# A change to a kernel

A Trainium2 kernel in raw Bass. Each change is traced through the code before it is run; then its result is given, and at the end why.

## The inputs

The reference program's inputs, by name, type and shape:

~~~text
x: float32 [8, 256, 256]
ctx_1024: float32 [8, 256, 256]
mask_BxSxS2_ik1: int32 [8, 256, 256]
L0_xattn_Wq: float32 [256, 256]
L0_xattn_bq: float32 [256]
L0_xattn_Wk: float32 [256, 256]
L0_xattn_bk: float32 [256]
L0_xattn_Wv: float32 [256, 256]
L0_xattn_bv: float32 [256]
L0_xattn_Wo: float32 [256, 256]
L0_xattn_bo: float32 [256]
L0_ffn_router_W: float32 [256, 8]
L0_ffn_router_b: float32 [8]
L0_ffn_W1: float32 [8, 256, 1024]
L0_ffn_b1: float32 [8, 1024]
L0_ffn_W2: float32 [8, 1024, 256]
L0_ffn_b2: float32 [8, 256]
L1_xattn_w_q: float32 [1024, 256]
L1_xattn_w_k: float32 [1024, 256]
L1_xattn_w_v: float32 [1024, 256]
L1_xattn_w_o: float32 [256, 1024]
L1_ffn_gate_w: float32 [8, 256]
L1_ffn_w1: float32 [8, 1024, 256]
L1_ffn_w2: float32 [8, 256, 1024]
L1_ffn_w3: float32 [8, 1024, 256]
L2_ffn_CB: float32 [256, 256]
L2_ffn_SCB: float32 [256]
L2_ffn_bias: float32 [256]
L3_xattn_Wq: float32 [256, 256]
L3_xattn_bq: float32 [256]
L3_xattn_Wk: float32 [256, 256]
L3_xattn_bk: float32 [256]
L3_xattn_Wv: float32 [256, 256]
L3_xattn_bv: float32 [256]
L3_ffn_w1: float32 [1024, 256]
L3_ffn_conv_w: float32 [1024, 1, 3]
L3_ffn_conv_b: float32 [1024]
L3_ffn_w2: float32 [256, 1024]
~~~

## The kernel

This version passes the check below. Parts that the changes do not touch are left out, as marked.

~~~python
from contextlib import ExitStack, contextmanager
import concourse.bass as bass
from concourse import mybir
F32 = mybir.dt.float32
F32R = mybir.dt.float32r
BF16 = mybir.dt.bfloat16
I32 = mybir.dt.int32
U32 = mybir.dt.uint32
ALU = mybir.AluOpType
ACT = mybir.ActivationFunctionType
AX = mybir.AxisListType
P = 128
B, S, D = 8, 256, 256
DK = D // P
TT = B * S // P
TB = S // P
# ... lines 17 to 23 left out
class Stages:
    def __init__(self, nc):
        self.nc, self.ours, self.cleared = nc, [], []
    def for_indirect(self, name):
        return self.nc.alloc_semaphore(name=name)
# ... lines 29 to 40 left out
def attention0(nc, top, x, xt, io, consts, router, load_consts, make_consts):
# ... lines 42 to 44 left out
    HALF, ROWS = P // 2, 3 * D0
    AHEAD = U + 1
# ... lines 47 to 49 left out
    with top.stage() as ctx:
# ... lines 51 to 69 left out
        xn0, xn1 = sb("xn0", [P, TB, D]), sb("xn1", [P, TB, D])
# ... lines 71 to 73 left out
        ps = ctx.enter_context(nc.psum_tensor("a0_ps", [P, 8, 512], F32))
        O = ps[:, OB:OB + 2, :].rearrange("p a (c n) -> p (a c) n", c=2)
        (q_in, k_in, v_in, out_in, ctx_in0, ctx_in1, mask_in, set_done, ones_set, q_proj, k_proj, v_proj, q_high, k_high, q_low, k_low,
         q_stacked, v_out, neg_ready, s_ready, max_done, mt_ready, mhi_done, mlo_done, mrow_landed, st_ready,
         exp_done, pv_done, o_out, sums_ready, l_ready, recip_done, wide_done, norm_done, wo_ready, resid_done,
         x_in0, x_in1, half_set, parts_done, stats0, stats1, root_chain, root0, root1, norm0, norm1, turned0, turned1,
         out0, out1, routed, logits_out, stored, ident_in, consts_in, consts_made) = (
             top.semaphore("a0_" + n) for n in (
                 "q_in", "k_in", "v_in", "out_in", "ctx_in0", "ctx_in1", "mask_in", "set_done", "ones_set", "q_proj", "k_proj", "v_proj",
                 "q_high", "k_high", "q_low", "k_low", "q_stacked", "v_out", "neg_ready", "s_ready", "max_done",
                 "mt_ready", "mhi_done", "mlo_done", "mrow_landed", "st_ready", "exp_done", "pv_done", "o_out",
                 "sums_ready", "l_ready", "recip_done", "wide_done", "norm_done", "wo_ready", "resid_done",
                 "x_in0", "x_in1", "half_set", "parts_done", "stats0", "stats1", "root_chain", "root0", "root1", "norm0", "norm1",
                 "turned0", "turned1", "out0", "out1", "routed", "logits_out", "stored", "ident_in", "consts_in", "consts_made"))
# ... lines 88 to 90 left out
        def is_batch(b):
            return 0 <= b < B
        def is_unit(m):
            return 0 <= m < B * U
        def bank(m):
            return ST if m < AHEAD and m % 2 else SC
        def to_stack(engine, w, n, b):
            for t, which in enumerate(PARTS[w]):
                if which == n:
                    for j in range(DK):
                        engine.dma_start((qs, ks)[w][j * HALF + t * D0:j * HALF + (t + 1) * D0, b % 3, :, :].bitcast(F32),
                                         part[:, n, w, j, :].bitcast(F32)).then_inc((q_stacked, k_stacked)[w], 16)
        steps = range(-3 * U, B * U + U + 5)
        @block.sync
        def _(sp):
            def load_ctx(b):
                sp.wait_ge(v_proj, b - 1)
                sp.dma_start(ctxT[:, b % 2, :, :], io["ctxT"][b].rearrange("(k p) s -> p k s", p=P)
                             ).then_inc(ctx_in[b % 2], 16)
            def load_mask(b):
                if b >= 1:
                    sp.wait_ge(neg_ready, b)
                sp.dma_start(mask[:, :, :], io["mask"][b].rearrange("(t p) s -> p t s", p=P)).then_inc(mask_in, 16)
                sp.dma_start(maskT[:, :, :], io["maskT"][b].rearrange("(t p) s -> p t s", p=P)).then_inc(mask_in, 16)
            def stack(b):
                if b >= 3:
                    sp.wait_ge(st_ready, (b - 2) * U)
                sp.wait_ge(q_high, b + 1)
                to_stack(sp, 0, 0, b)
                sp.wait_ge(q_low, b + 1)
                to_stack(sp, 0, 1, b)
                if b >= 1:
                    sp.wait_ge(k_high, b + 1)
                    to_stack(sp, 1, 0, b)
                    sp.wait_ge(k_low, b + 1)
                    to_stack(sp, 1, 1, b)
            def shift_rows(b):
                sp.wait_ge(mlo_done, b + 1)
                for n in range(2):
                    for j in range(2):
                        row = j * HALF + ROWS + n
                        sp.dma_start(qs[row:row + 1, b % 3, :, :].bitcast(F32), mpart[j * U:(j + 1) * U, n, :].bitcast(F32)
                                     ).then_inc(mrow_landed, 16)
            def load_x(b):
                if b >= 2:
                    sp.wait_ge(x_in[b % 2], 16 * (b // 2))
                sp.dma_start(x[:, b * TB:(b + 1) * TB, :], io["x"][b].rearrange("(t p) d -> p t d", p=P)).then_inc(x_in[b % 2], 16)
            def store(b):
                sp.wait_ge(norm1, TB * (b + 1))
                sp.dma_start(xs.rearrange("(n p) d -> p n d", p=P)[:, b * TB:(b + 1) * TB, :], xn1[:, :, :]
                             ).then_inc(stored, 16)
            load_x(0)
            sp.dma_start(consts["ident"][:, :], io["ident"]).then_inc(ident_in, 16)
            load_mask(0)
            load_x(1)
            sp.dma_start(wv[:, :, :], io["a0_wv"].rearrange("k p n -> p k n")).then_inc(v_in, 16)
            sp.dma_start(bv[:, :], io["a0_bv"]).then_inc(v_in, 16)
            sp.dma_start(wo[:, :, :], io["a0_wo"].rearrange("k p n -> p k n")).then_inc(out_in, 16)
            for i in range(-2, B + 2):
                if is_batch(i + 2):
# ... lines 151 to 157 stand in the diff
                if i == 0:
                    load_consts(sp, consts_in)
                if is_batch(i - 2):
# ... lines 161 to 166 stand in the diff
            def project(w, which, src, done):
                for c in range(DK):
                    for k in range(DK):
                        mm = pe.matmul(ps[:, MB + which, c * S:(c + 1) * S], w[:, k, c * P:(c + 1) * P], src[k],
                                       start=(k == 0), stop=(k == DK - 1))
                mm.then_inc(done, 1)
            def queries(b):
                if b == 0:
                    pe.wait_ge(q_in, 16)
                pe.wait_ge(out0, b + 1)
                if b >= 4:
                    pe.wait_ge(resid_done, b - 3)
                project(wq, 0, [xt[:, k, b * S:(b + 1) * S] for k in range(DK)], q_proj)
            def keys(b):
                if b == 0:
                    pe.wait_ge(k_in, 16 * 2)
                pe.wait_ge(ctx_in[b % 2], 16 * (b // 2 + 1))
                if b >= 1:
                    pe.wait_ge(v_out, b)
                project(wk, 1, [ctxT[:, b % 2, k, :] for k in range(DK)], k_proj)
            def values(b):
                pe.wait_ge(k_low, b + 1)
                if b == 0:
                    pe.wait_ge(v_in, 16 * 2)
                if b >= 3:
                    pe.wait_ge(norm_done, 2 * (b - 2))
                for t in range(TB):
                    for k in range(DK):
                        mm = pe.matmul(ps[:, MB + 1, t * S:(t + 1) * S], ctxT[:, b % 2, k, t * P:(t + 1) * P], wv[:, k, :],
# ... lines 196 to 205 stand in the diff
                        r = slice(j * HALF, j * HALF + rows)
                        mm = pe.matmul(ps[:, first + j, t * S:(t + 1) * S], left[r, b % 3, u, t * P:(t + 1) * P],
                                       right[r, b % 3, u, :], start=opens and t == 0, stop=True, skip_group_check=True)
# ... lines 209 to 219 stand in the diff
                    if k >= 1:
                        pe.wait_ge(exp_done, k)
                    if k == 0:
# ... lines 223 to 228 stand in the diff
                    pairs(bank(m), qs, ks, ROWS, m // U, m % U, True).then_inc(s_ready, 1)
                if is_unit(k):
                    if k % U == 0:
                        pe.wait_ge(mrow_landed, (k // U + 1) * 64)
                    pairs(ST, ks, qs, ROWS + 2, k // U, k % U, False).then_inc(st_ready, 1)
            def turn_maxima(b):
                pe.wait_ge(max_done, b * U + U)
                if b >= 1:
                    pe.wait_ge(o_out, 2 * (b - 1) + 1)
                for t in range(TB):
                    mm = pe.transpose(ps[0:H, OB, t * P:(t + 1) * P], top_s[:, t, :, :].rearrange("p j u -> p (j u)"),
                                      consts["ident"][:, :])
                mm.then_inc(mt_ready, 1)
            def weigh(b, n):
                pe.wait_ge(exp_done, b * U + (2 * n + 2))
                if n == 0:
                    pe.wait_ge(v_out, b + 1)
                    pe.wait_ge(mlo_done, b + 1)
                    if b == 0:
                        pe.wait_ge(ones_set, 2)
                    else:
                        pe.wait_ge(recip_done, b)
                if n == NG // 2 and b >= 1:
                    pe.wait_ge(o_out, 2 * b)
                if n == NG // 2:
                    pe.wait_ge(out0, min(b + 4, B))
                    if b >= 2:
                        pe.wait_ge(logits_out, b - 1)
                for t in range(TB):
                    for g in range(G):
                        mm = pe.matmul(O[W * g:W * (g + 1), n, :], V[:, b % 3, t, G * n + g, :],
                                       pT[:, n % 2, g, t, :], start=(t == 0), stop=(t == TB - 1))
                mm.then_inc(pv_done, 1)
            def turn_sums(b):
                if b + 1 < B:
                    pe.wait_ge(mlo_done, b + 2)
                pe.wait_ge(o_out, b * 2 + 2)
                for n in range(NG):
                    for t in range(TB):
                        c = (n % 2 * TB + t) * P
                        mm = pe.transpose(ps[:, OB + n // 2, c:c + P], oraw[:, n, t * P:(t + 1) * P],
                                          consts["ident"][:, :])
                mm.then_inc(sums_ready, 1)
            def spread_sums(b):
                made = min(b + 4, B)
                pe.wait_ge(wide_done, b + 1)
                pe.wait_ge(q_low, made)
                pe.wait_ge(k_low, made)
                if b + 3 >= B:
                    pe.wait_ge(v_out, B)
                for c in range(2):
                    for n in range(2):
                        for t in range(TB):
                            g0 = ((2 * c + n) * TB + t) * G
                            mm = pe.transpose(ps[:, MB + c, (n * TB + t) * P:(n * TB + t + 1) * P],
                                              wide[:, g0:g0 + G, :].rearrange("p g w -> p (g w)"),
                                              consts["ident"][:, :])
                    mm.then_inc(l_ready, 1)
            def output(b, t):
                if b == 0 and t == 0:
                    pe.wait_ge(out_in, 16)
                if t == 0:
                    pe.wait_ge(norm_done, b * 2 + 2)
                for n in range(NG):
                    mm = pe.matmul(ps[:, MB, t * S:(t + 1) * S], onorm[:, n, t * P:(t + 1) * P], wo[:, n, :],
                                   start=(n == 0), stop=(n == NG - 1))
                if t == TB - 1:
                    mm.then_inc(wo_ready, 1)
            def turn_rows(b, xn, normed, done):
                for t in range(TB):
                    pe.wait_ge(normed, TB * b + t + 1)
                    for n in range(DK):
                        mm = pe.transpose(ps[:, OB + 1, n * S + t * P:n * S + (t + 1) * P], xn[:, t, n * P:(n + 1) * P],
                                          consts["ident"][:, :])
                mm.then_inc(done, 1)
            def route(b):
                pe.wait_ge(out1, b + 1)
                for t in range(TB):
                    for n in range(DK):
                        row = b * S + t * P
# ... lines 309 to 314 stand in the diff
                if u == 0 and is_batch(i + 2):
                    queries(i + 2)
                if u == 0 and is_batch(i - 1):
# ... lines 318 to 324 stand in the diff
                        pe.wait_ge(recip_done, i)
                    if i >= 3:
                        pe.wait_ge(logits_out, i - 2)
# ... lines 328 to 347 stand in the diff
                    values(i + 2)
                if u == 7 and is_batch(i):
                    weigh(i, NG - 1)
        @block.gpsimd
        def _(pool):
            pool.memset(half[:, :], -0.5).then_inc(half_set, 1)
            pool.memset(ks[:, :, :, :].bitcast(F32), 1.0).then_inc(set_done, 1)
            pool.wait_ge(half_set, 1)
            def widen(b):
                pool.wait_ge(recip_done, b + 1)
                if b >= 1:
                    pool.wait_ge(l_ready, b * 2)
                pool.tensor_copy(wide[:, :, :], recip[:, :].unsqueeze(2).to_broadcast([P, NG * TB * G, W])
                                 ).then_inc(wide_done, 1)
            step = chained(pool, root_chain)
            def root(b, mv, stats_done, rstd, normed, done):
                pool.wait_ge(stats_done, b + 1)
                if b >= 1:
                    pool.wait_ge(normed, TB * b)
                step(pool.tensor_scalar(ve[:, :], mv[:, :, 1], 1.0, EPS, ALU.mult, ALU.add))
                step(pool.tensor_tensor(guess[:, :], ve[:, :], half[:, :], ALU.pow))
                step(pool.tensor_tensor(square[:, :], guess[:, :], guess[:, :], ALU.mult))
                step(pool.tensor_tensor(ve[:, :], square[:, :], ve[:, :], ALU.mult))
                step(pool.tensor_scalar(ve[:, :], ve[:, :], -0.5, 1.5, ALU.mult, ALU.add))
                pool.tensor_tensor(rstd[:, :], guess[:, :], ve[:, :], ALU.mult).then_inc(done, 1)
                pool.wait_ge(done, b + 1)
            for i in range(-3, B + 2):
                if is_batch(i + 3):
                    root(i + 3, mv0, stats0, rstd0, norm0, root0)
                if is_batch(i - 1):
                    widen(i - 1)
                if is_batch(i - 1):
                    root(i - 1, mv1, stats1, rstd1, norm1, root1)
        @block.scalar
        def _(act):
            act.dma_start(wk[:, :, :], io["a0_wk"].rearrange("k p n -> p k n")).then_inc(k_in, 16)
            act.dma_start(ctxT[:, 0, :, :], io["ctxT"][0].rearrange("(k p) s -> p k s", p=P)).then_inc(ctx_in[0], 16)
            act.dma_start(bqk[:, :, :], io["a0_bqk"]).then_inc(k_in, 16)
            act.dma_start(wq[:, :, :], io["a0_wq"].rearrange("k p n -> p k n")).then_inc(q_in, 16)
            act.dma_start(ctxT[:, 1, :, :], io["ctxT"][1].rearrange("(k p) s -> p k s", p=P)).then_inc(ctx_in[1], 16)
            def first_keys():
                act.wait_ge(set_done, 1)
                act.wait_ge(k_high, 1)
                to_stack(act, 1, 0, 0)
                act.wait_ge(k_low, 1)
                to_stack(act, 1, 1, 0)
            def rows_turned(b, ready, done):
                act.wait_ge(ready, b + 1)
                act.activation(xt[:, :, b * S:(b + 1) * S], ps[:, OB + 1, :].rearrange("p (k s) -> p k s", k=DK), ACT.Copy
                               ).then_inc(done, 1)
            def keep_logits(b):
                act.wait_ge(routed, b + 1)
                act.activation(logits[:, b * TB:(b + 1) * TB, :],
                               ps[:, OB + 1, 0:TB * E].rearrange("p (t e) -> p t e", t=TB), ACT.Copy).then_inc(logits_out, 1)
            def high(b, n, proj, done):
                act.wait_ge(proj, b + 1)
                if b >= 1:
                    act.wait_ge((q_stacked, k_stacked)[n], b * LAND)
                for c in range(DK):
                    a = act.activation(part[:, 0, n, c, :], ps[:, MB + n, c * S:(c + 1) * S], ACT.Identity,
                                       bias=bqk[:, n, c:c + 1])
                a.then_inc(done, 1)
            def exps(k):
                b, u = k // U, k % U
                act.wait_ge(st_ready, k + 1)
                if k >= 4:
                    act.wait_ge(pv_done, k // 2 - 1)
                act.activation(pT[:, u // 2 % 2, 2 * (u % 2):2 * (u % 2) + 2, :, :].rearrange("p j t n -> p j (t n)"),
                               ps[:, ST:ST + 2, :], ACT.Exp, scale=float(D0) ** -0.5).then_inc(exp_done, 1)
            def split_maxima(b):
                act.wait_ge(mt_ready, b + 1)
                if b >= 1:
                    act.wait_ge(mrow_landed, b * 64)
                act.mul(mpart[:, 0, :], ps[0:H, OB, 0:S], -1.0).then_inc(mhi_done, 1)
            for k in steps:
                i, u = k // U, k % U
                if is_unit(k):
                    exps(k)
                if u == 0 and is_batch(i + 2):
                    high(i + 2, 0, q_proj, q_high)
                if u == 1 and (i == -3 or i >= -1 and is_batch(i + 2)):
# ... lines 429 to 441 stand in the diff
        @block.vector
        def _(dve):
            count = [0]
            def statistics(b, st, mv, root_done, done):
                for t in range(TB):
                    dve.bn_stats(st[:, t, :], x[:, b * TB + t, :]).then_inc(parts_done, 1)
                count[0] += TB
                dve.wait_ge(parts_done, count[0])
                if b >= 1:
                    dve.wait_ge(root_done, b)
                for t in range(TB):
                    ins = dve.bn_aggr(mv[:, t, :], st[:, t, :])
                ins.then_inc(done, 1)
            def normalise_rows(b, mv, rstd, root_done, turned, xn, done):
                dve.wait_ge(root_done, b + 1)
                if b >= 1:
                    dve.wait_ge(turned, b)
                for t in range(TB):
                    dve.tensor_scalar(xn[:, t, :], x[:, b * TB + t, :], mv[:, t, 0:1], rstd[:, t:t + 1],
                                      ALU.subtract, ALU.mult).then_inc(done, 1)
            def prepare(b):
                dve.wait_ge(mask_in, b * 32 + 32)
                if b >= 3:
                    dve.wait_ge(st_ready, (b - 2) * U)
                dve.tensor_scalar(neg[:, b % 3, :, :], mask[:, :, :], 0.0, NEG, ALU.is_equal, ALU.mult)
                dve.tensor_scalar(negT[:, b % 3, :, :], maskT[:, :, :], 0.0, NEG, ALU.is_equal, ALU.mult
                                  ).then_inc(neg_ready, 1)
            def low(b, n, ready, done):
                dve.wait_ge(ready, b + 1)
                for c in range(DK):
                    a = dve.scalar_tensor_tensor(out=part[:, 1, n, c, :], in0=ps[:, MB + n, c * S:(c + 1) * S],
                                                 scalar=bqk[:, n, c:c + 1], in1=part[:, 0, n, c, :],
                                                 op0=ALU.add, op1=ALU.subtract)
                a.then_inc(done, 1)
            def add_bias(b):
                dve.wait_ge(v_proj, b + 1)
                if b == 0:
                    dve.wait_ge(v_in, 16 * 2)
                if b >= 3:
                    dve.wait_ge(pv_done, (b - 2) * NG)
                dve.tensor_tensor(V[:, b % 3, :, :, 0:D0], ps[:, MB + 1, :].rearrange("p (t h w) -> p t h w", t=TB, h=H),
                                  bv[:, :].rearrange("p (h w) -> p h w", h=H).unsqueeze(1).to_broadcast([P, TB, H, D0]),
                                  ALU.add).then_inc(v_out, 1)
            def maximum(m):
                dve.wait_ge(s_ready, m + 1)
                if m % U == 0 and m:
                    dve.wait_ge(mt_ready, m // U)
                if m:
                    dve.wait_ge(max_done, m)
# ... lines 491 to 496 left out
                a.then_inc(max_done, 1)
# ... lines 498 to 501 left out
            def take_out(b, c):
                dve.wait_ge(pv_done, b * NG + 2 * c + 2)
                if b >= 1:
                    dve.wait_ge(norm_done, b * 2)
                    dve.wait_ge(sums_ready, b)
                dve.tensor_copy(oraw[:, 2 * c:2 * c + 2, :].rearrange("p a n -> p (a n)"), ps[:, OB + c, :]
                                ).then_inc(o_out, 1)
            def reciprocals(b):
                dve.wait_ge(sums_ready, b + 1)
                if b >= 1:
                    dve.wait_ge(wide_done, b)
                sums = ps[:, OB:OB + 2, :].rearrange("p a (n g w) -> p (a n) g w", g=G, w=W)[:, :, :, D0]
                dve.reciprocal(recip[:, :].rearrange("p (a g) -> p a g", g=G), sums).then_inc(recip_done, 1)
            def normalise(b):
                for c in range(2):
                    dve.wait_ge(l_ready, b * 2 + c + 1)
                    if b >= 1:
                        dve.wait_ge(wo_ready, b)
                    dve.tensor_tensor(onorm[:, 2 * c:2 * c + 2, :].rearrange("p a n -> p (a n)"),
                                      oraw[:, 2 * c:2 * c + 2, :].rearrange("p a n -> p (a n)"), ps[:, MB + c, :],
                                      ALU.mult).then_inc(norm_done, 1)
            def residual(b):
                dve.wait_ge(wo_ready, b + 1)
                xs = x[:, b * TB:(b + 1) * TB, :]
                dve.tensor_tensor(xs, ps[:, MB, :].rearrange("p (t d) -> p t d", t=TB), xs, ALU.add
                                  ).then_inc(resid_done, 1)
            for k in steps:
                i, u = k // U, k % U
                if is_unit(k + AHEAD):
                    if (k + AHEAD) % U == 0:
                        dve.wait_ge(neg_ready, (k + AHEAD) // U + 1)
                    maximum(k + AHEAD)
                if u == 0 and is_batch(i + 2):
                    low(i + 2, 0, q_high, q_low)
                if u == 0 and is_batch(i + 3):
                    dve.wait_ge(x_in[(i + 3) % 2], 16 * ((i + 3) // 2 + 1))
                    statistics(i + 3, st0, mv0, root0, stats0)
                if i == -3 and u == 0:
                    dve.wait_ge(ident_in, 16)
                    make_consts(dve, consts_made, False)
                    dve.wait_ge(consts_made, 2)
                if i == 1 and u == 4:
                    dve.wait_ge(consts_in, consts["loads"])
                    make_consts(dve, consts_made, True)
                if u == 2 and is_batch(i + 3):
                    normalise_rows(i + 3, mv0, rstd0, root0, turned0, xn0, norm0)
                if i == -3 and u == 3:
                    dve.wait_ge(k_in, 16 * 2)
                    low(0, 1, k_high, k_low)
                if i == -2 and u == 1:
# ... lines 552 to 558 stand in the diff
                if u == 1 and is_batch(i - 1):
# ... lines 560 to 566 stand in the diff
                if u == 4 and is_batch(i):
                    take_out(i, 0)
                if u == 5 and is_batch(i - 1):
                    residual(i - 1)
                if u == 6 and is_batch(i - 1):
                    dve.wait_ge(resid_done, i)
                    statistics(i - 1, st1, mv1, root1, stats1)
                if u == 6 and is_batch(i + 1):
                    split_maxima(i + 1)
                if u == 7 and is_batch(i + 2):
                    add_bias(i + 2)
                if u == 7 and is_batch(i):
                    take_out(i, 1)
def split_weights(nc, ctx, io, spare):
    H64 = H * D1
    names = ("wq", "wk", "wv", "wo")
    shapes = ([P, DK, H64], [P, DK, H64], [P, DK, H64], [P, H64 // P, D])
    high = [ctx.enter_context(nc.sbuf_tensor("a1_%s_high" % n, s, F32R)) for n, s in zip(names, shapes)]
    low = [ctx.enter_context(nc.sbuf_tensor("a1_%s_low" % n, s, F32R)) for n, s in zip(names, shapes)]
    raw = [spare[:, n, :] for n in range(2)]
    FIRST = 4
    def beside(pool, i, loaded, made):
        def load(n):
            if n >= 2:
                pool.wait_ge(made, 4 * (n - 1))
            pool.dma_start(raw[n % 2].rearrange("p (a n) -> p a n", a=shapes[n][1]),
                           io["a1_" + names[n]].rearrange("k p n -> p k n")).then_inc(loaded, 16)
        if i in (1, 2):
            load(i - 1)
        if FIRST <= i < FIRST + 16:
            n, step = divmod(i - FIRST, 4)
            cols = slice(step // 2 * H64, (step // 2 + 1) * H64)
            h, l = (t[:, :, :].rearrange("p a n -> p (a n)")[:, cols] for t in (high[n], low[n]))
            if step == 0:
                pool.wait_ge(loaded, 16 * (n + 1))
            if step % 2 == 0:
                pool.tensor_copy(h, raw[n % 2][:, cols]).then_inc(made, 1)
            else:
                pool.wait_ge(made, 4 * n + step)
                pool.tensor_tensor(l, raw[n % 2][:, cols], h, ALU.subtract).then_inc(made, 1)
            if step == 3 and n < 2:
                load(n + 2)
    return high, low, beside
EARLY_IN_ROUTING, EARLY = 3, 5
def kept_context(nc, top, xt, io):
    def sb(name, shape):
        return top.enter_context(nc.sbuf_tensor("k_" + name, shape, F32))
    kept = {"ctx": sb("ctx", [P, B, DK, S]), "wk": sb("wk", [P, DK, D]), "wv": sb("wv", [P, DK, D]),
            "bk": sb("bk", [P, DK]), "bv": sb("bv", [P, D]),
            "V": xt[:, :, :].rearrange("p k n -> p (k n)").rearrange("p (b t d) -> p b t d", b=B, t=TB)}
# ... lines 617 to 637 left out
def attention1(nc, top, x, xt, io, consts, weights, ys, dest, share, router, kept, load_projections):
# ... lines 639 to 643 left out
    AHEAD, BEHIND, ROUTE = U - 3, 2 * U + 7, 3 * U + 3
    rw, logits, xs = router
    with top.stage() as ctx:
# ... lines 647 to 663 left out
        ps = ctx.enter_context(nc.psum_tensor("a1_ps", [P, 8, 512], F32))
        o_ps = ps[:, TB_:TB_ + 2, TRI:TRI + P]
        (ctx_in0, ctx_in1, src_high, src_split, qk_proj, v_proj, qk_high, qk_low,
         v_out, s_ready, max_done, bias_done, exp_done, recip_done, shares_done, t_ready, t_out0, t_out1, pv_done,
         o_high, o_low, wo_ready, resid_done, half_set, added, parts_done, stats2, stats3, root_chain, root2, root3,
         norm2, norm3, turned2, turned3, out2, out3, routed, logits_out, stored, projections_in) = (
             top.semaphore("a1_" + n) for n in (
                 "ctx_in0", "ctx_in1", "src_high", "src_split",
                 "qk_proj", "v_proj", "qk_high", "qk_low", "v_out", "s_ready",
                 "max_done", "bias_done", "exp_done", "recip_done", "shares_done", "t_ready", "t_out0", "t_out1",
                 "pv_done", "o_high", "o_low", "wo_ready", "resid_done", "half_set", "added", "parts_done", "stats2",
                 "stats3", "root_chain", "root2", "root3", "norm2", "norm3", "turned2", "turned3", "out2", "out3",
                 "routed", "logits_out", "stored", "projections_in"))
# ... lines 677 to 680 left out
        def is_batch(b):
            return 0 <= b < B
# ... lines 683 to 686 left out
        def is_unit(n):
            return 0 <= n < B * U
# ... lines 689 to 712 left out
        def _(pe):
# ... lines 714 to 743 left out
            def turn(u):
# ... lines 745 to 748 left out
                elif u == 1:
# ... lines 750 to 756 left out
            def scores(u):
# ... lines 758 to 764 left out
                if behind(u + 1, ROUTE) is not None:
                    pe.wait_ge(logits_out, behind(u + 1, ROUTE) + 1)
                if behind(u + 1, BEHIND) is not None:
                    pe.wait_ge(out3, behind(u + 1, BEHIND) + 1)
                for i in range(2):
                    for t in range(TB):
                        diagonal = t * (S + P)
                        pe.matmul(ps[:, SB + 2 * s + i, diagonal:diagonal + P], consts["identb"][:, :],
                                  consts["tri"][:, 0, :], start=(t == 0), stop=False, skip_group_check=True)
                pe.wait_ge(qk_low, upto(u))
                for t in range(TB):
                    for n, (a, b) in enumerate(PASSES):
                        for i in range(2):
                            r = slice(i * W, (i + 1) * W)
                            mm = pe.matmul(ps[:, SB + 2 * s + i, t * S:(t + 1) * S],
                                           qk[r, s, a, 0, t * P:(t + 1) * P], qk[r, s, b, 1, :], start=False, stop=(n == len(PASSES) - 1),
                                           skip_group_check=True)
                mm.then_inc(s_ready, 1)
            def project(u):
# ... lines 784 to 788 left out
                for which, w in enumerate((wq, wk)):
                    mm = three(ps[:, QK, which * S:(which + 1) * S],
                               [[a[:, c, c0 * P:(c0 + 1) * P] for c in range(DK)] for a in w],
                               [[src[:, slot, which, a, c, :] for c in range(DK)] for a in range(2)])
# ... lines 793 to 802 left out
            def turn_rows(b, n, xn, normed, done):
                for t in range(TB):
                    pe.wait_ge(normed, TB * b + t + 1)
                    if n >= 5 and t == 0:
                        pe.wait_ge(exp_done, upto(min(n - 3, B * U - 2), 4))
                    for k in range(DK):
                        mm = pe.transpose(ps[:, SB, k * S + t * P:k * S + (t + 1) * P], xn[:, t, k * P:(k + 1) * P],
                                          consts["ident"][:, :])
                mm.then_inc(done, 1)
            def route(b, n):
                pe.wait_ge(out3, b + 1)
                pe.wait_ge(exp_done, upto(min(n - 3, B * U - 2), 4))
                if b >= 1:
                    pe.wait_ge(logits_out, b)
                for t in range(TB):
                    for k in range(DK):
                        row = b * S + t * P
                        mm = pe.matmul(ps[:, SB + 1, t * E:(t + 1) * E], xt[:, k, row:row + P], rw[:, k, :],
                                       start=(k == 0), stop=(k == DK - 1))
                mm.then_inc(routed, 1)
            turn_rows(0, 0, xn2, norm2, turned2)
            for n in steps:
                if is_unit(n - TURN):
                    turn(n - TURN)
                if is_unit(n - SCORE):
                    scores(n - SCORE)
                if is_unit(n) and n % 4 == 1:
                    project_values(n)
                if in_front(n, 3) is not None:
                    turn_rows(in_front(n, 3), n, xn2, norm2, turned2)
                if behind(n, ROUTE) is not None:
                    route(behind(n, ROUTE), n)
                if behind(n, BEHIND) is not None:
                    if behind(n, BEHIND) >= 1:
                        pe.wait_ge(out3, behind(n, BEHIND))
                    turn_rows(behind(n, BEHIND), n, xn3, norm3, turned3)
                if is_unit(n - OUT):
                    output(n - OUT)
                if is_unit(n - VALUE):
                    values(n - VALUE)
                if is_unit(n):
                    project(n)
        @block.scalar
        def _(act):
# ... lines 847 to 858 left out
            def keep_logits(b):
                act.wait_ge(routed, b + 1)
                act.activation(logits[:, b * TB:(b + 1) * TB, :], ps[:, SB + 1, 0:TB * E].rearrange("p (t e) -> p t e", t=TB),
                               ACT.Copy).then_inc(logits_out, 1)
# ... lines 863 to 869 left out
            def exps(u):
# ... lines 871 to 873 left out
                if u >= 2:
                    act.wait_ge(t_ready, upto(u - 2))
                    act.wait_ge(recip_done, upto(u - 2))
# ... lines 877 to 895 left out
            for n in steps:
                if is_unit(n - TURN):
                    turned(n - TURN)
                if is_unit(n - SCORE):
                    exps(n - SCORE)
                if is_unit(n) and n % 4 == 1:
# ... lines 902 to 909 left out
                if is_unit(n):
# ... lines 911 to 914 left out
        def _(dve):
# ... lines 916 to 959 left out
            def maxima(u):
# ... lines 961 to 965 left out
                for t in range(TB):
                    dve.tensor_reduce(top_s[:, s, t, :], ps[:, SB + 2 * s:SB + 2 * s + 2, t * S:t * S + P * (t + 1)], AX.X, ALU.max
                                      ).then_inc(max_done, 1)
                dve.wait_ge(max_done, upto(u, 2))
# ... lines 970 to 977 left out
            def reciprocals(u):
# ... lines 979 to 982 left out
                dve.reciprocal(recip[:, s, :, :], total[:, s, :, :]).then_inc(recip_done, 1)
# ... lines 984 to 991 left out
            for n in steps:
                if is_unit(n - TURN):
                    turned(n - TURN)
                if is_unit(n - SHARE):
                    reciprocals(n - SHARE)
                if is_unit(n - SCORE):
                    maxima(n - SCORE)
                if is_unit(n - VALUE):
                    out_parts(n - VALUE)
                if is_unit(n) and n % 4 == 1:
                    value_half(n)
                if is_unit(n - OUT) and (n - OUT) % U == U - 1:
                    residual(n - OUT)
                if is_unit(n):
# ... lines 1006 to 1021 left out
        def _(pool):
# ... lines 1023 to 1048 left out
            def shares(u):
                s = u % 2
                pool.wait_ge(recip_done, upto(u))
# ... lines 1052 to 1061 left out
            for n in steps:
                if is_unit(n - SHARE):
# ... lines 1064 to 1166 left out
def expert_weights(nc, ctx, tag, io, gated):
# ... lines 1168 to 1176 left out
    w["first"] = [nc.alloc_semaphore(name=tag + "first%d" % s) for s in range(2)]
    w["arrivals"] = [16 * (3 if gated else 4), 16 * (3 if gated else 2)]
    def load_first(sp, table, s):
        e = sp.value_load(table[0:1, s + 2:s + 3], min_val=0, max_val=E - 1)
        sp.dma_start(w["w1"][:, s, :, :], io[tag + "w1"][bass.ds(e, 1)].rearrange("e (k p) f -> p (e k) f", p=P)
                     ).then_inc(w["first"][s], 16)
        if gated:
            sp.dma_start(w["w3"][:, s, :, :], io[tag + "w3"][bass.ds(e, 1)].rearrange("e (k p) f -> p (e k) f", p=P)
                         ).then_inc(w["first"][s], 16)
        elif s == 0:
            sp.dma_start(w["b1"][:, :, :], io[tag + "b1"]).then_inc(w["first"][0], 16)
            sp.dma_start(w["b2"][:, :, :], io[tag + "b2"]).then_inc(w["first"][0], 16)
        sp.dma_start(w["w2"][:, s, :, :], io[tag + "w2"][bass.ds(e, 1)].rearrange("e (k p) d -> p (e k) d", p=P)
                     ).then_inc(w["first"][s], 16)
    return w, load_first
def dispatch(nc, top, tag, hots, dest, table, NT, order, consts, load_first, xs, weights, kept=None):
# ... lines 1193 to 1200 left out
        tiles, end, base = (sb(n, [P, E]) for n in ("tiles", "end", "base"))
# ... lines 1202 to 1324 left out
def expert_tiles(nc, top, tag, xs, ys, table, order, NT, io, consts, weights, gated, meanwhile=None, ahead=None, beside=None):
# ... lines 1326 to 1328 left out
    with top.stage() as ctx:
# ... lines 1330 to 1338 left out
        py = ctx.enter_context(nc.psum_tensor(tag + "py", [P, 2, 512], F32))
# ... lines 1340 to 1363 left out
        def _(sp):
# ... lines 1365 to 1379 left out
            for s in range(2):
                sp.wait_ge(weights["first"][s], weights["arrivals"][s])
# ... lines 1382 to 1434 left out
        def _(act):
# ... lines 1436 to 1438 left out
            if not gated:
                act.sem_inc(h_out[0], 1)
                act.wait_ge(weights["first"][0], weights["arrivals"][0])
# ... lines 1442 to 1471 left out
        def _(dve):
# ... lines 1473 to 1477 left out
            else:
                dve.wait_ge(weights["first"][0], weights["arrivals"][0])
# ... lines 1480 to 1501 left out
def gated_tiles(nc, top, tag, xs, ys, table, order, NT, io, consts, weights, meanwhile, ahead, kept):
# ... lines 1503 to 1506 left out
    with top.stage() as ctx:
# ... lines 1508 to 1518 left out
        py = ctx.enter_context(nc.psum_tensor(tag + "py", [P, 2, 512], F32))
# ... lines 1520 to 1530 left out
        def tiles(engine, body):
            body(0, 0, 0, first=True)
# ... lines 1533 to 1538 left out
        def _(sp):
# ... lines 1540 to 1553 left out
            for s in range(2):
                sp.wait_ge(weights["first"][s], weights["arrivals"][s])
# ... lines 1556 to 1576 left out
        def _(pe):
# ... lines 1578 to 1606 left out
            def multiply(i, s, half, first=False, last=False):
# ... lines 1608 to 1610 left out
                if not first:
# ... lines 1612 to 1617 left out
        def _(act):
# ... lines 1619 to 1635 left out
            def gate(i, s, half, first=False, last=False):
# ... lines 1637 to 1644 left out
                if not first:
# ... lines 1646 to 1655 left out
        def _(dve):
# ... lines 1657 to 1673 left out
            def finish(i, s, half, first=False, last=False):
                weights_low(i, s)
                for q in range(Q):
                    dve.wait_ge(gate_done, i * 2 + (q + 1))
                    if not first:
# ... lines 1679 to 1681 left out
                if not first:
# ... lines 1683 to 1737 left out
def middle(nc, top, x, kept, io, consts, w, ys, dest, weights):
    K = len(weights)
    TURN, AOUT, KV, QP, SC, KP, VP, TP = range(8)
    with top.stage() as ctx:
# ... lines 1742 to 1759 left out
        ps = ctx.enter_context(nc.psum_tensor("m_ps", [P, 8, 512], F32))
        gathered = [top.for_indirect("m_gathered%d" % s) for s in range(2)]
        (cx_in0, cx_in1, half_set, scaled, added, parts_done, stats4, stats5, stats6, root_chain,
         root4, root5, root6, norm4, norm5, norm6, turned4, turned5, turned6, out4, out5, out6, kv_ready, kv_out,
         a_ready, resid4, biased, s_ready, resid5, q_ready, q_out, k_ready, k_out, v_ready, v_out, sc_ready, max_done,
         shift_done, exp_done, p_turned, p_out, recip_done, pv_ready, resid6, stats7, asum_done, sum_ready, wchain,
         w1_near, w2_near, w1_done, w2_done) = (top.semaphore("m_" + n) for n in (
# ... lines 1767 to 1769 left out
             "resid5", "q_ready", "q_out", "k_ready", "k_out", "v_ready", "v_out", "sc_ready", "max_done",
             "shift_done", "exp_done", "p_turned", "p_out", "recip_done", "pv_ready", "resid6", "stats7", "asum_done",
# ... lines 1772 to 1775 left out
        def is_batch(b):
            return 0 <= b < B
# ... lines 1778 to 1838 left out
        def _(dve):
# ... lines 1840 to 1868 left out
            def maxima(b):
                dve.wait_ge(sc_ready, b + 1)
                dve.tensor_reduce(top_s[:, :], bank(SC), AX.X, ALU.max).then_inc(max_done, 1)
                dve.wait_ge(max_done, b + 1)
# ... lines 1873 to 1882 left out
            def residual6(b):
# ... lines 1884 to 1886 left out
                dve.reciprocal(rl[:, :], l[:, :]).then_inc(recip_done, 1)
                dve.wait_ge(pv_ready, b + 1)
                dve.wait_ge(recip_done, b + 1)
# ... lines 1890 to 2084 left out
        def _(act):
# ... lines 2086 to 2102 left out
            def exps(b):
                act.wait_ge(shift_done, b + 1)
                if b >= 1:
                    act.wait_ge(recip_done, b)
# ... lines 2107 to 2144 left out
def bit_ffn(nc, top, x, ident, consts, w, out):
    BANKS = 3
    with top.stage() as ctx:
# ... lines 2148 to 2181 left out
        def is_batch(n):
            return 0 <= n < B
        def upto(pair, i, of=1):
# ... lines 2185 to 2193 left out
        def _(dve):
# ... lines 2195 to 2255 left out
            def tile_scale(pair, b, t, k):
                i = TB * b + t
                c = slice(t, t + 1)
# ... lines 2259 to 2307 left out
        def _(act):
# ... lines 2309 to 2330 left out
            def silu(pair, b, half):
                fs = slice(4 * half, 4 * half + 4)
# ... lines 2333 to 2374 left out
        def _(pe):
# ... lines 2376 to 2404 left out
            def turn_back(pair, b, t):
# ... lines 2406 to 2409 left out
                for f in range(FT):
                    mm = pe.transpose(pb[:, f, :], sq[:, t, f * P:(f + 1) * P], consts["identb"][:, :])
# ... lines 2412 to 2438 left out
def build(nc, io, out):
    with ExitStack() as top:
# ... lines 2441 to 2451 left out
        ident, identb = sb("ident", [P, P]), sb("identb", [P, P], BF16)
# ... lines 2453 to 2460 left out
        consts = {"ident": ident, "identb": identb, "ones": ones, "tri": tri, "thr": thr, "token": token,
                  "index": index, "rank": rank, "rb0": rb0, "fresh": fresh, "belowb": belowb, "onesb": onesb}
        consts["loads"] = 16 * 10
# ... lines 2464 to 2471 left out
        def make_consts(dve, made, loaded):
            if not loaded:
                dve.tensor_copy(identb[:, :], ident[:, :]).then_inc(made, 1)
# ... lines 2475 to 2560 left out
~~~

## The check

Each version is built for the chip and then run in the instruction-level simulator with its race detector on. The run must end, and the outputs must be finite and agree with the reference within bounds. A version can fail by a data race, a semaphore race, a deadlock, NaN or inf, wrong values, a read of memory that it has not written, or a refusal by the build. The simulator fills memory that was never written with NaN and refuses most reads of bytes that still belong to an earlier tile. The race detector takes semaphore waits and drains, with what follows from them, as order. Queue order serves between TensorE's matmuls and transposes, except in the row-tile case below; on another engine it does not order a compute instruction's write after an earlier compute instruction's read, whatever the distance. It also counts as data races, when nothing orders them, two engines on one PSUM bank and 32-partition quadrant, reads included; two matmuls from different row tiles of one tiling mode into one bank and quadrant; and two Pool instructions in which different Q7 cores both read or both write the same 16 partitions, the cores being counted from each operand's start partition. A wait on an engine's compute instruction covers its earlier compute instructions. Most reads of SBUF or PSUM bytes last written under another tensor's name are refused, padding included.

## Change 1, to the kernel above

~~~diff
--- before.py
+++ after.py
@@ -151,7 +151,7 @@
                     stack(i + 2)
                 if is_batch(i + 4):
                     load_x(i + 4)
-                if is_batch(i + 3):
+                if i < 0 and is_batch(i + 3):
                     load_mask(i + 3)
                 if is_batch(i + 3) and i + 3 >= 2:
                     load_ctx(i + 3)
@@ -161,6 +161,8 @@
                     store(i - 2)
                 if is_batch(i + 1):
                     shift_rows(i + 1)
+                if i >= 0 and is_batch(i + 3):
+                    load_mask(i + 3)
             sp.wait_ge(stored, 16 * B)
         @block.tensor
         def _(pe):
@@ -196,10 +198,13 @@
                                        start=(k == 0), stop=(k == DK - 1))
                 mm.then_inc(v_proj, 1)
             def shut(first, which, b):
-                for j in range(2):
-                    for t in range(TB):
-                        pe.matmul(ps[:, first + j, t * S:(t + 1) * S], consts["identb"][:, :], which[:, b % 3, t, :],
-                                  start=(t == 0), stop=False, skip_group_check=True)
+                for t in range(TB):
+                    for cross in range(2):
+                        for j in range(2):
+                            r = slice(j * HALF, (j + 1) * HALF)
+                            pe.matmul(ps[:, first + (j ^ cross), t * S:(t + 1) * S], consts["identb"][r, :],
+                                      which[r, b % 3, t, :], start=(t == 0 and cross == 0), stop=False,
+                                      skip_group_check=True)
             def pairs(first, left, right, rows, b, u, opens):
                 for t in range(TB):
                     for j in range(2):
@@ -209,11 +214,8 @@
                 return mm
             def scores(k):
                 m = k + AHEAD
-                if is_unit(m):
-                    if m >= AHEAD:
-                        pe.wait_ge(max_done, m)
-                    elif m >= 2:
-                        pe.wait_ge(max_done, m - 1)
+                if k == 0:
+                    pe.wait_ge(max_done, AHEAD)
                 if is_unit(k):
                     if k % U == 0:
                         pe.wait_ge(neg_ready, k // U + 1)
@@ -223,6 +225,10 @@
                         pe.wait_ge(consts_made, 2)
                     shut(ST, negT, k // U)
                 if is_unit(m):
+                    if m >= AHEAD:
+                        pe.wait_ge(max_done, m)
+                    elif m >= 2:
+                        pe.wait_ge(max_done, m - 1)
                     if m % U == 0:
                         pe.wait_ge(q_stacked, (m // U + 1) * LAND)
                         pe.wait_ge(k_stacked, (m // U + 1) * LAND)
@@ -309,6 +315,12 @@
                         mm = pe.matmul(ps[:, OB + 1, t * E:(t + 1) * E], xt[:, n, row:row + P], rw[:, n, :],
                                        start=(n == 0), stop=(n == DK - 1))
                 mm.then_inc(routed, 1)
+            def rows_behind(i):
+                pe.wait_ge(out0, min(i + 4, B))
+                pe.wait_ge(recip_done, min(i, B))
+                if i >= 3:
+                    pe.wait_ge(logits_out, i - 2)
+                turn_rows(i - 2, xn1, norm1, turned1)
             for k in steps:
                 i, u = k // U, k % U
                 scores(k)
@@ -318,7 +330,7 @@
                     turn_sums(i - 1)
                 if u == 1 and (i == -3 or i >= -1 and is_batch(i + 2)):
                     keys(max(i + 2, 0))
-                if u == 2 and is_batch(i + 3):
+                if u == (2 if i < 0 else 3) and is_batch(i + 3):
                     if i == -3:
                         pe.wait_ge(ident_in, 16)
                     if i >= 1:
@@ -328,20 +340,20 @@
                     turn_rows(i + 3, xn0, norm0, turned0)
                 if u == 3 and is_batch(i - 1):
                     spread_sums(i - 1)
-                if u == 3 and is_batch(i - 2):
-                    pe.wait_ge(out0, min(i + 4, B))
-                    pe.wait_ge(recip_done, min(i, B))
-                    if i >= 3:
-                        pe.wait_ge(logits_out, i - 2)
-                    turn_rows(i - 2, xn1, norm1, turned1)
-                if u == (6 if i == B else 4) and is_batch(i - 2):
-                    if i == 2:
-                        pe.wait_ge(consts_in, consts["loads"])
+                if i >= B and u == 3 and is_batch(i - 2):
+                    rows_behind(i)
+                if i >= B and u == (6 if i == B else 4) and is_batch(i - 2):
                     route(i - 2)
                 if u in (2, 4, 6) and is_batch(i):
                     weigh(i, u // 2 - 1)
                 if u in (4, 5) and is_batch(i - 1):
                     output(i - 1, u - 4)
+                if i < B and u == 4 and is_batch(i - 2):
+                    rows_behind(i)
+                if i < B and u == 5 and is_batch(i - 2):
+                    if i == 2:
+                        pe.wait_ge(consts_in, consts["loads"])
+                    route(i - 2)
                 if u == 6 and is_batch(i + 1):
                     turn_maxima(i + 1)
                 if u == 7 and is_batch(i + 2):
@@ -429,13 +441,13 @@
                     if i == -3:
                         act.wait_ge(k_in, 16 * 2)
                     high(max(i + 2, 0), 1, k_proj, k_high)
-                if u == 2 and is_batch(i + 3):
+                if u == (2 if i < 0 else 3) and is_batch(i + 3):
                     rows_turned(i + 3, turned0, out0)
                 if i == -3 and u == 3:
                     first_keys()
-                if u == 3 and is_batch(i - 2):
+                if u == (4 if i < B else 3) and is_batch(i - 2):
                     rows_turned(i - 2, turned1, out1)
-                if u == (6 if i == B else 4) and is_batch(i - 2):
+                if u == (5 if i < B else 6 if i == B else 4) and is_batch(i - 2):
                     keep_logits(i - 2)
                 if u == 6 and is_batch(i + 1):
                     split_maxima(i + 1)
@@ -552,7 +564,7 @@
                     dve.memset(V[:, :, :, :, :], 0.0).then_inc(ones_set, 1)
                     dve.wait_ge(ones_set, 1)
                     dve.memset(V[:, :, :, :, D0:D0 + 1].rearrange("p s t h w -> p (s t) h w"), 1.0).then_inc(ones_set, 1)
-                if u == 2 and is_batch(i - 2):
+                if u == (4 if i < B else 2) and is_batch(i - 2):
                     if i >= 3:
                         dve.wait_ge(stored, 16 * (i - 2))
                     normalise_rows(i - 2, mv1, rstd1, root1, turned1, xn1, norm1)
@@ -560,7 +572,7 @@
                     reciprocals(i - 1)
                 if u == 1 and i >= -1 and is_batch(i + 2):
                     low(i + 2, 1, k_high, k_low)
-                if u == 2 and is_batch(i + 2):
+                if u == (2 if i < 0 else 5) and is_batch(i + 2):
                     prepare(i + 2)
                 if u == 3 and is_batch(i - 1):
                     normalise(i - 1)
~~~

### Trace

1. The hunks, in order.
- Sync: `load_mask(i + 3)` keeps its place for i < 0 and moves after `shift_rows(i + 1)` for i >= 0 (`mask`, `maskT`, `mask_in`, `neg_ready`).
- `shut`: each full 128-row matmul becomes two 64-row matmuls, over `cross` and `j`, into banks `first` and `first + 1`.
- `scores`: the `max_done` wait moves after the ST part, and k == 0 gains `wait_ge(max_done, AHEAD)`.
- PE: `rows_behind` is new. Turning of xn0 goes to u == 3 for i >= 0. Turning of xn1 goes to u == 4 and routing to u == 5 for i < B (bank OB + 1).
- Scalar: `rows_turned` and `keep_logits` follow those slots.
- Vector: `normalise_rows(i - 2)` goes to u == 4 for i < B, and `prepare(i + 2)` to u == 5 for i >= 0.

2. Constants. P = 128, so HALF = 64. `weigh` runs at u = 2, 4, 6, 7, and `if u == 7` appears as the last slot. With D = 256 and `ROWS = 3 * D0` inside a 64-row half, U = 8, AHEAD = 9 and D0 = 16 are consistent, giving ROWS = 48. The definitions of U and D0 are left out, but the finding of step 8 needs only HALF = 64.

3. Mask move. Could a wait close a circle? For batch 3 (sync i = 0), `shift_rows(1)` waits `mlo_done` 2, given by vector `split_maxima(1)` at (0,6). `load_mask(3)` waits `neg_ready` 3, from `prepare(2)` at (0,5). `prepare(3)` at (1,5) waits `mask_in` 128, which those earlier slots supply. Its reader `maximum(24)` runs at k = 15, which is (1,7), after it. For batch 2, `load_mask(2)` is at i = -1, waiting `neg_ready` 2 from `prepare(1)` at (-1,2). In the last trip, `load_mask(7)` is at i = 4 and `prepare(7)` at (5,5), with `maximum(56)` at k = 47 = (5,7). No circle. Overwriting `mask` stays behind `sp.wait_ge(neg_ready, b)`.

4. `prepare(b)` overwrites `neg[:, b % 3]` and `negT`. It waits `st_ready, (b - 2) * U`; for b = 3 at (1,5) that is 8, met by PE k = 7. That instruction, and everything before it on PE, has read slot 0 of batch 0. Closed.

5. `scores`. Does the ST shut at k now run ahead of a reader of ST? At k = 0 ST was last used by scores m = 1, 3, 5, 7 (`bank(m)`), read by `maximum`. `pe.wait_ge(max_done, AHEAD)` = 9 covers m = 0..8. At k = 1 and later, `pe.wait_ge(exp_done, k)` covers the exps read of the preceding unit. The SC bank pair still has `max_done, m` before its shut, with m = 10 waiting for 10 maxima at k = 1. The vector engine reaches `maximum(9)` in its own k = 0 after `s_ready` 10 from PE k = 0, so that wait can be met.

6. The moved turning and routing. At PE (2,4) the order is `scores`, `weigh(2,1)`, `output(1,0)`, `rows_behind(2)`. The last waits `out0` 6, given by the scalar engine at (2,3) for batch 5, and `norm1`, given by vector (2,4). Vector at (2,4) needs `root1` 1, from pool i = 1 after `stats1` at (1,6). Scalar at (2,4) copies after `turned1`. PE (2,5) routes after `out1` 1, scalar (2,5) keeps the logits, and `weigh(2,2)` at u == 6 waits `logits_out` 1 before it writes OB + 1. Next, the turn of batch i + 3 at u == 3 waits `logits_out, i - 2`, which is the previous route. At i = 8 and 9 the old slots remain: PE, scalar and vector agree on 3/3/2 and 6/6 for i = 8, and 3/3/2 and 4/4 for i = 9. At i = 7, `rows_behind(5)` and route at u == 5 precede i = 8's turning, which waits `logits_out` 6. Bank OB + 1 stays guarded.

7. Operands of the new `shut`. `consts["identb"][r, :]` is 64 rows by 128 columns of the bf16 identity, and `which[r, b % 3, t, :]` is 64 rows by 256. Both start at partition 0 or 64, so the operands match. The product fills output partitions 64j..64j+63 with the mask and writes zeros on the others, so all 128 output partitions, in four quadrants, are written each time. The two halves summed equal the old product. For t = 0, cross = 0 each bank gets one `start`, and the `start=False` matmuls after it overwrite where the bits are clear (t = 1, cross = 0) and accumulate where they are set (cross = 1). In queue order the values are right.

8. Is queue order enough here? Take `shut(ST, negT, 0)`, t = 0:
- cross 0, j 0: rows 0..63, bank ST, start.
- cross 0, j 1: rows 64..127, bank ST + 1, start.
- cross 1, j 0: rows 0..63, bank ST + (0 ^ 1) = ST + 1.
- cross 1, j 1: rows 64..127, bank ST + (1 ^ 1) = ST.

The second and third go one after the other from row tile 64 and row tile 0 of the same 64-row tiling, into bank ST + 1, all quadrants. The first and fourth do the same in bank ST. No semaphore increment or wait stands between them: the loop body is `pe.matmul(...)` alone. The Trainium skill's PSUM page says different row tiles cannot access one bank at the same time and that software must synchronise them. It also reports that two TensorE writes from different row tiles of one tiling mode into one bank and quadrant raise a collision. The alternation by `j ^ cross` keeps adjacent matmuls on different banks only within one cross value.

9. Was this present before? The old `shut` used all 128 rows, one full tile. `pairs` sends row half j only to bank `first + j`, so every bank met one 64-row tile. Now `pairs` half 0 also enters bank ST + 0 after `shut` wrote it from half 1 (t = 1, cross 1), again with nothing but the queue between. That is a second instance; in the SC shuts and pairs for later m the only waits are for stacks or `max_done`, outside the shut's own loop.

10. Weighing. The moved waits form no circle in the printed lines, and the buffers and bank OB + 1 keep their guards. The first `shut` call puts two row tiles of one tiling mode into one bank and quadrant without order, on every schedule, and the check counts that as a data race. The sums themselves would be right, so no value fault should be met earlier. The forecast is a data race inside `shut`.

Verdict before the run: it fails with a data race (chance of passing: 4 in 100).

### Result

The version failed with a data race.

~~~text
PsumBankConflict: PSUM bank conflict (core 0): PE WRITE(a0_ps) and the earlier PE WRITE(a0_ps) both use PSUM bank 1, partitions 0-31, and nothing orders them: the earlier instruction is PE instruction #76 and engine PE is only synchronized with PE instructions through #70. PSUM collision: two Tensor Engine matmuls from different row tiles (stationary operands at SBUF partitions 64 and 0, tiling mode 64x128) write the same PSUM bank quadrant (partitions 0-127 and 0-127) without ordering. The PE array runs different row tiles of one tiling mode concurrently; on trn2 this is NRT error 1004 (PSUM_COLLISION) at 4 or more fp32 columns per matmul and silently wrong sums at 1-2 columns.
Prior Instruction I-406 :  PE Matmult out=[dt.float32@a0_ps_set+512:[[4096, 128], [1, 256]]] in=[dt.bfloat16@a0_negT_set+98304:[[1536, 64], [1, 256]], dt.bfloat16@identb_set+8192:[[128, 64], [1, 128]]] start_tensor_calc=True stop_tensor_calc=False tile_size=(64, 128) tile_position=(64, 0) 
Current Instruction I-407 :  PE Matmult out=[dt.float32@a0_ps_set+512:[[4096, 128], [1, 256]]] in=[dt.bfloat16@a0_negT_set:[[1536, 64], [1, 256]], dt.bfloat16@identb_set:[[128, 64], [1, 128]]] start_tensor_calc=False stop_tensor_calc=False tile_size=(64, 128) tile_position=(0, 0) 
~~~

## Trying a fix

Step 8 found it: I-406 is its second matmul (`cross` 0, `j` 1, partition 64) and I-407 its third (`cross` 1, `j` 0, partition 0), both writing PSUM bank 1. Each bank must receive a full-row mask matmul, which also closes step 9's instance in `pairs`.

~~~diff
--- before.py
+++ after.py
@@ -200,10 +200,7 @@
             def shut(first, which, b):
                 for t in range(TB):
-                    for cross in range(2):
-                        for j in range(2):
-                            r = slice(j * HALF, (j + 1) * HALF)
-                            pe.matmul(ps[:, first + (j ^ cross), t * S:(t + 1) * S], consts["identb"][r, :],
-                                      which[r, b % 3, t, :], start=(t == 0 and cross == 0), stop=False,
-                                      skip_group_check=True)
+                    for j in range(2):
+                        pe.matmul(ps[:, first + j, t * S:(t + 1) * S], consts["identb"][:, :],
+                                  which[:, b % 3, t, :], start=(t == 0), stop=False, skip_group_check=True)
             def pairs(first, left, right, rows, b, u, opens):
                 for t in range(TB):
~~~

The mask matmuls again use all 128 rows, so two half-row tiles never meet in one bank. Only half j of `pairs` enters bank `first + j` afterwards. Each bank starts once at t = 0, and the alternation of banks stays. The moved waits, turning, routing and mask loads stay as changed; a fault of theirs behind the first is the remaining risk, but their producers all appear in time in the printed slots. Chance of passing: 91 in 100.

The patched version passed the check.

The run confirms that full-row matmuls in `shut` cure the fault and that the rest of the change passes with them; no hunk was tested alone, and the patched version was not run on a chip. The patch gives up the row split and keeps `t` outermost. The forecast's "their producers all appear in time in the printed slots" goes too far: the increments of `mlo_done` stand in no printed line. Its "must" is too strong as well: a wait that covers the earlier row tile before the later one enters the bank would also order the two.

## Why change 1 failed

Queue order does not cover two matmuls from different row tiles of one tiling mode in one bank and quadrant. That rule stands in the check's text and the message, and the Trainium skill's PSUM page agrees. Before the change, the full-row `shut` had no second row tile, and `pairs` sent each half to a bank of its own.

A chip would be harmed: the PSUM page and the message give error 1004 at 4 or more fp32 columns, and these matmuls write 256. The chip was not run.

The trace in hindsight. The forecast of the trace was right, and step 8 decided it.

Step 5 is false where it says "The SC bank pair still has `max_done, m` before its shut", and step 9 where it speaks of "the SC shuts". The printed `scores` calls `shut` only as `shut(ST, negT, k // U)`; the `bank(m)` scores open with `pairs(..., True)`. Step 6 misnames a call: at i = 7 the code calls `rows_behind(7)`, which turns the rows of batch 5, and not `rows_behind(5)`.

Step 4 closes the `neg` overwrite by PE reads alone; who reads `neg` is not printed, and part of the body of `maximum` is left out.

Step 9's second instance, `pairs` entering after `shut`, was never reported by itself; the patched version lacks it. Its "nothing but the queue between" holds only as a statement of order: the `max_done` and `mrow_landed` waits and the `pairs` into `bank(m)` can stand between, but none of those waits covers the `shut` of that k. The failing run did not settle the wait moves of steps 3 to 6. The patched version keeps them and passes, which bears out their conclusion in the simulator for the moves together.

To carry over. When a full-height matmul is split into row halves, list the row tile and the bank of every matmul in issue order, and look for two different row tiles of that tiling mode meeting in one bank and quadrant with no wait or explicit drain between them that covers the earlier one, including the other matmuls into the same bank.
